# A change to a kernel

A Trainium2 kernel in Tile. Each change is traced through the code before it is run; then its result is given, and at the end why.

## The inputs

The reference program's inputs, by name, type and shape:

~~~text
L0_attn_x: float32 [8, 512, 128]
L0_attn_W_in: float32 [4, 128, 776]
L0_attn_conv_w: float32 [4, 512, 4]
L0_attn_conv_b: float32 [4, 512]
L0_attn_dt_bias: float32 [4, 8]
L0_attn_A_log: float32 [4, 8]
L0_attn_D: float32 [4, 8]
L0_attn_gate_norm_w: float32 [4, 256]
L0_attn_W_out: float32 [4, 256, 128]
L0_attn_block_norm_w: float32 [4, 128]
L0_attn_final_norm_w: float32 [128]
L0_ffn_norm_weight: float32 [128]
L0_ffn_router_w: float32 [8, 128]
L0_ffn_sw1: float32 [128, 512]
L0_ffn_sb1: float32 [512]
L0_ffn_sw2: float32 [512, 128]
L0_ffn_sb2: float32 [128]
L0_ffn_ew1: float32 [8, 128, 512]
L0_ffn_eb1: float32 [8, 512]
L0_ffn_ew2: float32 [8, 512, 128]
L0_ffn_eb2: float32 [8, 128]
L0_c: float32 [8, 128]
L0_wmod: float32 [128, 768]
~~~

## The kernel

This version passes the check below. Parts that the changes do not touch are left out, as marked.

~~~python
from contextlib import ExitStack
import concourse.bass as bass
import concourse.tile as tile
from concourse import mybir
from concourse._compat import with_exitstack
from concourse.masks import make_identity
F32 = mybir.dt.float32
I32 = mybir.dt.int32
AF = mybir.ActivationFunctionType
ALU = mybir.AluOpType
AX = mybir.AxisListType
PSUM = bass.MemoryType.PSUM
P = 128
Q = 128
HD = 32
GROUP = 2
TT = 256
LEAD = 4
XB = 5
LAGS = (0.0, 0.1, 0.2, 0.3, 0.0, 0.6, 0.9, 0.2, 1.2, -0.2, 1.5)
LOG1P = (
    0.99999997,
    -0.499994931,
    0.333190968,
    -0.248429818,
    0.191060051,
    -0.136632423,
    0.0782259104,
    -0.0295052133,
    0.0052326879,
)
@with_exitstack
def adaln_mamba_moe(
    ctx: ExitStack,
    tc: tile.TileContext,
    x: bass.AP,
    W_in: bass.AP,
    conv_w: bass.AP,
    conv_b: bass.AP,
    dt_bias: bass.AP,
    A_log: bass.AP,
    D: bass.AP,
    gate_w: bass.AP,
    W_out: bass.AP,
    block_w: bass.AP,
    final_w: bass.AP,
    ffn_w: bass.AP,
    router_w: bass.AP,
    sw1: bass.AP,
    sb1: bass.AP,
    sw2: bass.AP,
    sb2: bass.AP,
    ew1: bass.AP,
    eb1: bass.AP,
    ew2: bass.AP,
    eb2: bass.AP,
    c: bass.AP,
    wmod: bass.AP,
    out: bass.AP,
):
    nc = tc.nc
    B, L, DM = x.shape
    NL, _, NPROJ = W_in.shape
    DI = W_out.shape[1]
    NH = D.shape[1]
    E, _, FH = ew1.shape
    NC = L // Q
    NB = DI // P
    NX = NB + 2
    KT = conv_w.shape[2]
    HB = P // HD
    FK = FH // P
    DT0 = NPROJ - NH
    E1 = E + 1
    T = B * L
    ER = T
    NT = (2 * T + E * (TT - 1)) // TT
    RW = DM + 2
    batches = []
    for g in range(2, B // 2 + 1):
        n = NT if 2 * g == B else -(-(4 * g * L - E * (TT - 1)) // TT)
        batches.append((g, batches[-1][2] if batches else 0, n))
    const = ctx.enter_context(tc.tile_pool(name="const", bufs=1))
    stay = ctx.enter_context(tc.tile_pool(name="stay", bufs=B // 2))
    small = ctx.enter_context(tc.tile_pool(name="small", bufs=4))
    norm = ctx.enter_context(tc.tile_pool(name="norm", bufs=4))
    into = ctx.enter_context(tc.tile_pool(name="into", bufs=3))
    cT = const.tile([P, B], F32, name="cT")
    wm = const.tile([P, 6 * DM], F32, name="wm")
    bw = const.tile([P, NL + 1], F32, name="bw")
    nw = bw[:, NL:]
    gw = const.tile([P, NL, NB], F32, name="gw")
    cw = const.tile([P, NL, NX, KT], F32, name="cw")
    cbias = const.tile([P, NL, NX], F32, name="cbias")
    dtb = const.tile([P, NL, NH], F32, name="dtb")
    negA = const.tile([P, NL, NH], F32, name="negA")
    Dch = const.tile([P, NL, NB], F32, name="Dch")
    fw = const.tile([P, DM], F32, name="fw")
    hs = {}
    with nc.allow_non_contiguous_dma(reason="small parameters, laid out once"):
        nc.scalar.dma_start(cT, c.rearrange("b d -> d b"))
        nc.scalar.dma_start(wm, wmod)
        nc.gpsimd.dma_start(bw[:, :NL], block_w.rearrange("l p -> p l"))
        nc.gpsimd.dma_start(cw, conv_w.rearrange("l (k p) t -> p l k t", p=P))
        nc.gpsimd.dma_start(cbias, conv_b.rearrange("l (k p) -> p l k", p=P))
    ident = const.tile([P, P], F32, name="ident")
    make_identity(nc, ident)
    ones = const.tile([P, P], F32, name="ones")
    nc.gpsimd.memset(ones, 1.0)
    upto = const.tile([P, P], F32, name="upto")
    nc.gpsimd.affine_select(
        out=upto, in_=ones, pattern=[[1, P]], compare_op=ALU.is_ge, fill=0.0, base=0, channel_multiplier=-1
    )
    unread = const.tile([P, DM], F32, name="unread")
    mhalf = const.tile([P, 2 * NC], F32, name="mhalf")
    nc.gpsimd.memset(mhalf, -0.5)
    sc = const.tile([P, B], F32, name="sc")
    nc.scalar.activation(sc, cT, AF.Silu)
    scb = const.tile([P, B, P], F32, name="scb")
    nc.vector.tensor_copy(scb, sc.unsqueeze(2).to_broadcast([P, B, P]))
    def load_small():
        with nc.allow_non_contiguous_dma(reason="small parameters, laid out once"):
            nc.sync.dma_start(
                dtb.rearrange("p l h -> p (l h)"),
                dt_bias.rearrange("l h -> (l h)").partition_broadcast(P),
            )
            nc.sync.dma_start(
                negA.rearrange("p l h -> p (l h)"),
                A_log.rearrange("l h -> (l h)").partition_broadcast(P),
            )
            yield
            for q in range(HB):
                nc.sync.dma_start(
                    Dch[q * HD : (q + 1) * HD],
                    D.rearrange("l (k q) -> q l k", q=HB)[q].partition_broadcast(HD),
                )
            nc.sync.dma_start(gw, gate_w.rearrange("l (k p) -> p l k", p=P))
            yield
            nc.sync.dma_start(fw, final_w.partition_broadcast(P))
            nc.sync.dma_start(nw, ffn_w.unsqueeze(1))
    def step(gen):
        return gen is not None and next(gen, gen) is not gen
    def finish(gen):
        while step(gen):
            pass
    def rsqrt(dst, src, scale, eps):
        nc.gpsimd.tensor_scalar(dst, src, scale, eps, ALU.mult, ALU.add)
        nc.gpsimd.tensor_tensor(dst, dst, mhalf[:, : dst.shape[1]], ALU.pow)
    def squares(ht, ss):
        for s in range(NC):
            nc.scalar.activation(unread, ht[:, s, :], AF.Square, accum_out=ss[:, s : s + 1])
    def layernorm_mod(xt, scale, shift, ht, name, on_pool):
        st = small.tile([P, NC, 6], F32, tag="st", name=f"st{name}")
        mv = small.tile([P, NC, 2], F32, tag="mv", name=f"mv{name}")
        rs = small.tile([P, NC], F32, tag="rs", name=f"rs{name}")
        off = small.tile([P, G2], F32, tag="poff", name=f"off{name}")[:, :NC]
        for s in range(NC):
            nc.vector.bn_stats(st[:, s, :], xt[:, s, :])
        for s in range(NC):
            nc.vector.bn_aggr(mv[:, s, :], st[:, s, :])
        yield
        rsqrt(rs, mv[:, :, 1], 1.0, 1e-5)
        if on_pool:
            eng = nc.gpsimd
            for s in range(NC):
                eng.tensor_scalar(
                    ht[:, s, :], xt[:, s, :], mv[:, s, 0:1], rs[:, s : s + 1], ALU.subtract, ALU.mult
                )
        else:
            eng = nc.vector
            nc.gpsimd.tensor_mul(off, mv[:, :, 0], rs)
            nc.gpsimd.tensor_scalar_mul(off, off, -1.0)
            yield
            for s in range(NC):
# ... lines 175 to 181 left out
    def rms_transposed(b, eps, wcol, name, bank, pool, on_pool=False):
        ht = hs[b]
        ss = small.tile([P, NC], F32, tag="ss", name=f"ss{name}")
        squares(ht, ss)
        yield
        rs = small.tile([P, NC], F32, tag="rs", name=f"rr{name}")
        rsqrt(rs, ss, 1.0 / DM, eps)
        yield
        hn = norm.tile([P, NC, DM], F32, tag="hn", name=f"hn{name}")
        for s in range(NC):
            if on_pool:
                nc.gpsimd.tensor_scalar_mul(hn[:, s, :], ht[:, s, :], rs[:, s : s + 1])
            else:
                nc.scalar.activation(hn[:, s, :], ht[:, s, :], AF.Copy, scale=rs[:, s : s + 1])
# ... lines 196 to 199 left out
        hT = pool.tile([P, L], F32, tag="hT", name=f"hT{name}")
# ... lines 201 to 204 left out
    fp = ctx.enter_context(tc.tile_pool(name="fp", bufs=1))
    fx = ctx.enter_context(tc.tile_pool(name="fx", bufs=B // 2))
    frow = ctx.enter_context(tc.tile_pool(name="frow", bufs=2))
    f2 = ctx.enter_context(tc.tile_pool(name="f2", bufs=2))
    lists = ctx.enter_context(tc.tile_pool(name="lists", bufs=1, space=bass.MemoryType.DRAM))
    rwT = fp.tile([P, E], F32, name="rwT")
    b1 = fp.tile([P, E1, FK], F32, name="b1")
    b2 = fp.tile([P, DM], F32, name="b2")
    rank = fp.tile([P, E], F32, name="rank")
    below = fp.tile([P, P], F32, name="below")
    base = fp.tile([P, E], F32, name="base")
    tok = fp.tile([P, G2], F32, name="tok")
    blank = fp.tile([P, 2, RW], F32, name="blank")
    taken = [fp.tile([P, E], F32, name="taken0")]
    xg = lists.tile([E * ER + TT, RW], F32, name="xg")
    yg = lists.tile([2 * T + NT * TT, DM], F32, name="yg")
    mods = lists.tile([B, 4, DM], F32, name="mods")
    exact = dict(allow_small_or_imprecise_dtypes=True)
    nc.gpsimd.memset(taken[0], 0.0)
    nc.gpsimd.memset(blank, 0.0)
    nc.gpsimd.iota(blank[:, :, DM + 1], pattern=[[1, 2]], base=2 * T, channel_multiplier=2, **exact)
    def clear_lists():
        n = 2 * TT
        for k, r in enumerate(range(0, E * ER + TT, n)):
            n = min(n, E * ER + TT - r)
            nc.sync.dma_start(
                xg[r : r + n, :].rearrange("(n p s) w -> p n (s w)", p=P, s=2),
                blank.rearrange("p s w -> p (s w)").unsqueeze(1).to_broadcast([P, n // TT, 2 * RW]),
            )
            yield
    def prepare_experts(pool):
# ... lines 236 to 238 left out
        mod, mag = (pool.tile([P, NH, Q], F32, tag="dV", name=n)[:, :4, :DM] for n in ("mod", "mag"))
# ... lines 240 to 243 left out
        nc.vector.tensor_scalar(mag[:B, 2:, :], pv[:, 0:4:3, :], 0.0, 2.0, ALU.is_ge, ALU.mult)
        nc.gpsimd.iota(rank, pattern=[[-1, E]], base=E, channel_multiplier=0, **exact)
        nc.gpsimd.iota(base, pattern=[[ER, E]], base=0, channel_multiplier=0, **exact)
        yield
        nc.vector.tensor_scalar_max(mag[:B, :2, :], mag[:B, :2, :], 0.25)
        for k in range(2):
            nc.vector.scalar_tensor_tensor(
                mod[:B, 3 * k, :], mag[:B, 2 + k, :], -1.0, mag[:B, k, :], ALU.add, ALU.mult
            )
        nc.gpsimd.tensor_sub(below, upto, ident)
        nc.gpsimd.iota(tok, pattern=[[L, 2], [1, NC]], base=0, channel_multiplier=NC, **exact)
        yield
        nc.vector.tensor_mul(mod[:B, 0, :], mod[:B, 0, :], fw[:B])
# ... lines 257 to 265 left out
    hTx = {}
    sets = [(b, b + 1) for b in range(0, B, 2)]
    scratch = {"scb": scb.rearrange("p b q -> p (b q)"), "wm": wm}
    def carve(name, *dims):
        n = 1
        for d in dims:
            n *= d
        v, scratch[name] = scratch[name][:, :n], scratch[name][:, n:]
        return v if len(dims) == 1 else v.rearrange("p (a b) -> p a b", b=dims[1])
    def power(v, name):
        n = v.shape[1]
        y = small.tile([P, G2], F32, tag="py", name=f"py{name}")[:, :n]
        t = small.tile([P, G2], F32, tag="pt", name=f"pt{name}")[:, :n]
        nc.vector.tensor_single_scalar(t.bitcast(I32), v.bitcast(I32), 1, ALU.arith_shift_right)
        nc.vector.tensor_scalar(y.bitcast(I32), t.bitcast(I32), -1, 0x5F3759DF, ALU.mult, ALU.add)
        for _ in range(3):
            nc.vector.tensor_mul(t, y, y)
            nc.vector.scalar_tensor_tensor(t, t, -0.5, v, ALU.mult, ALU.mult)
            nc.vector.scalar_tensor_tensor(y, t, 1.5, y, ALU.add, ALU.mult)
        return y
    def one(engine, cost):
        return ((engine, cost),)
    def mean_squares(h, eps, name):
        n = h.shape[1]
        ss = small.tile([P, G2], F32, tag="pss", name=f"pss{name}")[:, :n]
        for j in range(n):
            if j % 2 == 0:
                yield one("ACT", 1.0), (), None
            nc.scalar.activation(unread, h[:, j, :], AF.Square, accum_out=ss[:, j : j + 1])
        yield one("DVE", 0.2), (), None
        v = small.tile([P, G2], F32, tag="pv", name=f"pv{name}")[:, :n]
        nc.vector.tensor_scalar(v, ss, 1.0 / DM, eps, ALU.mult, ALU.add)
        yield one("DVE", 2.2), (), None
        return power(v, name)
    def rejoin(g):
        seqs, early = sets[g], g < 2
        b0, n = seqs[0], len(seqs) * NC
        parts = [slice(i * NC, (i + 1) * NC) for i in range(len(seqs))]
        done = ("add", (NL - 1) * B * NC + seqs[-1] * NC + NC - 1)
        yield one("SP", 0.1), ((done, ("mods", g - 2)) if g > 1 else (done,)), None
        md = []
        for b in seqs:
            md.append(norm.tile([P, NC, DM], F32, tag="hn", name=f"md{b}"))
# ... lines 309 to 332 left out
        mv = small.tile([P, G2, 2], F32, tag="pmv", name=f"mvF{g}")[:, :n]
        for i in range(len(seqs)):
            yield one("DVE", 1.3), (), None
            st = small.tile([P, NC, 6], F32, tag="st", name=f"stF{g}_{i}")
# ... lines 337 to 341 left out
        v = small.tile([P, G2], F32, tag="pv", name=f"pvL{g}")[:, :n]
# ... lines 343 to 346 left out
        off = small.tile([P, G2], F32, tag="poff", name=f"off{g}")[:, :n]
# ... lines 348 to 354 left out
        for i, t in enumerate(parts):
            for k in (2, 1):
                yield one("DVE", 0.75), (), (("mods", g) if (i, k) == (len(parts) - 1, 1) else None)
                m = md[i][:, k, :].unsqueeze(1).to_broadcast([P, NC, DM])
                nc.vector.tensor_tensor(h[:, t, :], h[:, t, :], m, ALU.mult if k == 2 else ALU.add)
        rs = yield from mean_squares(h, 1e-8, f"G{g}")
        yield one("ACT", 0.4), (("sent", g - 2),), None
        rows = [frow.tile([P, G2, RW], F32, tag=f"row{c}", name=f"row{c}_{g}") for c in range(2)]
# ... lines 363 to 379 left out
        yield one("PE", 0.25 * n), (), ("routed", g), ("pr", g), None
        pr = pbank(f"pr{g}")
        for j in range(n):
            nc.tensor.matmul(
                pr[:, j * E : (j + 1) * E],
                hTx[b0 + j // NC][:, j % NC * P : (j % NC + 1) * P],
                rwT,
                start=True,
                stop=True,
            )
        def t3(tag):
            return f2.tile([P, G2, E], F32, tag=tag, name=f"{tag}{g}")[:, :n]
        def t2(tag):
            return f2.tile([P, G2], F32, tag=tag, name=f"{tag}{g}")[:, :n]
        def wide(col):
            return col.unsqueeze(2).to_broadcast([P, n, E])
        m = n * E
        yield one("ACT", 0.25), (), None, None, ("pr", g)
        p = t3("prob")
        nc.scalar.activation(p.rearrange("p s e -> p (s e)"), pr[:, :m], AF.Exp, scale=-1.0)
        yield one("DVE", 2.2), (), None
        rk = rank.unsqueeze(1).to_broadcast([P, n, E])
        nc.vector.tensor_scalar_add(p, p, 1.0)
        nc.vector.reciprocal(p, p)
        def first_largest(src, k):
            m, r, oh = t2(f"m{k}"), t2(f"r{k}"), t3(f"oh{k}")
            nc.vector.tensor_reduce(m, src, AX.X, ALU.max)
            nc.vector.tensor_tensor(oh, src, wide(m), ALU.is_equal)
            nc.vector.tensor_mul(oh, oh, rk)
            nc.vector.tensor_reduce(r, oh, AX.X, ALU.max)
            nc.vector.tensor_tensor(oh, oh, wide(r), ALU.is_equal)
            return m, oh
        m1, oh1 = first_largest(p, 1)
        yield one("DVE", 1.8), (), None
        rest = t3("rest")
        nc.vector.scalar_tensor_tensor(rest, oh1, -2.0, p, ALU.mult, ALU.add)
        m2, oh2 = first_largest(rest, 2)
        mx, before = t3("mx"), t3("before")
        nc.vector.tensor_add(mx, oh1, oh2)
        yield one("DVE", 2.5), ((("taken", g),) if g else ()), ("taken", g + 1)
        nc.vector.tensor_copy(before[:, 0, :], taken[g])
        nc.vector.tensor_copy(before[:, 1:, :], mx[:, : n - 1, :])
        src, w = before, 1
        while w < n:
            dst = t3(f"sum{w}")
            nc.vector.tensor_copy(dst[:, :w, :], src[:, :w, :])
            nc.vector.tensor_add(dst[:, w:, :], src[:, w:, :], src[:, : n - w, :])
            src, w = dst, 2 * w
        before = src
        taken.append(fp.tile([P, E], F32, name=f"taken{g + 1}"))
        nc.vector.tensor_add(taken[g + 1], before[:, n - 1, :], mx[:, n - 1, :])
        yield one("PE", 0.5), (), None, ("pos", g), None
        pp = pbank(f"pos{g}")
        nc.tensor.matmul(pp[:, :m], below, mx.rearrange("p s e -> p (s e)"), start=True, stop=False)
        nc.tensor.matmul(pp[:, :m], ones, before.rearrange("p s e -> p (s e)"), start=False, stop=True)
        yield one("DVE", 2.6), (), ("sorted", g), None, ("pos", g)
        den = t2("den")
        nc.vector.scalar_tensor_tensor(den, m1, 1e-6, m2, ALU.add, ALU.add)
        nc.vector.reciprocal(den, den)
        for c, w in enumerate((m1, m2)):
            nc.vector.tensor_mul(rows[c][:, :, DM], w, den)
        pos = rest
        nc.vector.tensor_add(
            pos, pp[:, :m].rearrange("p (s e) -> p s e", e=E), base.unsqueeze(1).to_broadcast([P, n, E])
        )
        for c, oh in enumerate((oh1, oh2)):
            nc.vector.tensor_mul(oh, oh, pos)
            ix = frow.tile([P, G2], mybir.dt.uint32, tag=f"ix{c}", name=f"ix{c}_{g}")[:, :n]
            at = t2(f"at{c}")
            nc.vector.tensor_reduce(at, oh, AX.X, ALU.add)
            nc.vector.tensor_copy(ix, at)
            for j in range(n):
                scatters.append((g, rows[c][:, j, :], ix[:, j : j + 1]))
    scatters = []
    def send():
        for g, seqs in enumerate(sets):
            for k in range(2 * NC * len(seqs)):
                last = k == 2 * NC * len(seqs) - 1
                yield one("POOL", 1.27), (("sorted", g),), ("sent", g) if last else None
                of, row, ix = scatters.pop(0)
                assert of == g
                i = scatter(xg, row, ix, "rows")
                tc.add_to_no_dep_group(f"rows{g}", i)
    def scatter(to, of, ix, group):
        i = nc.gpsimd.indirect_dma_start(
            out=to, out_offset=bass.IndirectOffsetOnAxis(ap=ix, axis=0), in_=of, in_offset=None
        )
        tc.declare_no_dep(i.ins, group=group, reason="the rows that they write are distinct")
        tc.add_to_no_dep_group(group, i.ins)
        return i.ins
    front = ctx.enter_context(ExitStack())
    xbp = front.enter_context(tc.tile_pool(name="xbp", bufs=XB, side="right"))
    psP = front.enter_context(tc.tile_pool(name="psP", bufs=3, space=PSUM))
    wip = front.enter_context(tc.tile_pool(name="wip", bufs=2, side="right"))
    spare, pools, pick = [], {"P": psP}, ["P"]
    def pbank(name):
        pool, tag = pools[pick[0]], "p"
        if spare:
            pool, tag = spare[0]
            spare.append(spare.pop(0))
        return pool.tile([P, 512], F32, tag=tag, name=name)
    ordered = {*tc.nc.engines} - {mybir.EngineType.Pool}
    accs, w12 = {}, []
    home = {b: g for g, seqs in enumerate(sets) for b in seqs}
    hds, phs, pes = {}, {}, {}
    def shared_products():
        for b in range(B + 1):
            for k in range(FK if b < B else 0):
                yield one("PE", 0.87), (("routed", home[b]), ("weights", 0)), ("ph", b, k), ("ph", b, k), None
                phs[b, k] = ph = pbank(f"phs{b}_{k}")
                nc.tensor.matmul(ph[:, :L], w12[0][:, k * P : (k + 1) * P], hTx[b], start=True, stop=True)
            for s in range(NC if b else 0):
                yield (
                    one("PE", 0.9),
                    (("hidden", b - 1),),
                    ("pe", b - 1) if s == NC - 1 else None,
                    ("pe", b - 1) if s == 0 else None,
                    None,
                )
                if s == 0:
                    hd, pes[b - 1] = hds.pop(b - 1), pbank(f"pes{b - 1}")
                for k in range(FK):
                    nc.tensor.matmul(
                        pes[b - 1][:, s * DM : (s + 1) * DM],
                        hd[:, k, s * P : (s + 1) * P],
                        w12[1][:, k * P : (k + 1) * P],
                        start=(k == 0),
                        stop=(k == FK - 1),
                    )
    def shared_copies():
        for b in range(B + 1):
            for k in range(FK if b < B else 0):
                needs = (("ph", b, k),)
                if k == 0 and b < XB:
                    needs = (("ph", b, k), ("out", (NL * B - XB + b + 1) * NC - 1))
                yield one("ACT", 0.69), needs, ("hidden", b) if k == FK - 1 else None, None, ("ph", b, k)
                if k == 0:
                    hds[b] = xbp.tile([P, NX, L], F32, tag="xbc", name=f"hds{b}")
                ph = phs.pop((b, k))
                nc.scalar.activation(hds[b][:, k, :], ph[:, :L], AF.Relu, bias=b1[:, E, k : k + 1])
            if b:
                yield one("ACT", 0.6), (("pe", b - 1),), None, None, ("pe", b - 1)
                accs[b - 1] = hp[(b - 1) // 2][:, (b - 1) % 2]
                nc.scalar.copy(accs[b - 1].rearrange("p s d -> p (s d)"), pes.pop(b - 1))
    tab, done = {}, []
    def tables(k):
        g, j0, j1 = batches[k]
        n = j1 - j0
        def wide(v):
            return v.unsqueeze(1).to_broadcast([P, n, E])
        def cols(name, *dims):
            return fc.tile([P, *dims], F32, name=f"{name}{k}")
        yield one("PE", 0.3), (("taken", g), ("done", k - 1)), None, ("pn", k), None
        pn = pbank(f"pn{k}")
        nc.tensor.matmul(pn[:, :E], ones, taken[g], start=True, stop=True)
        yield one("DVE", 4.0), (), None, None, ("pn", k)
        full, c, ends, starts, off = cols("full", E, ER // TT), *(cols(v, E) for v in ("c", "ends", "starts", "off"))
        nc.vector.tensor_tensor(
            full, pn[:, :E].unsqueeze(2).to_broadcast([P, E, ER // TT]), ahead[g == len(sets)], ALU.is_gt
        )
        nc.vector.tensor_reduce(c, full, AX.X, ALU.add)
        if k:
            nc.vector.tensor_sub(c, c, done[-1])
        nc.vector.tensor_copy(ends, c)
        for e in range(1, E):
            nc.vector.tensor_add(ends[:, e : e + 1], ends[:, e - 1 : e], c[:, e : e + 1])
        nc.vector.tensor_sub(starts, ends, c)
        if k:
            nc.vector.tensor_sub(off, starts, done[-1])
        else:
            off = starts
        yield one("DVE", 4.5), (), None
        mine, past = cols("mine", n, E), cols("past", n, E)
        nc.vector.tensor_tensor(past, tiles[:, :n], wide(ends), ALU.is_ge)
        nc.vector.tensor_tensor(mine, tiles[:, :n], wide(starts), ALU.is_ge)
        nc.vector.tensor_sub(mine, mine, past)
        at, ex, row = (cols(v, n) for v in ("at", "ex", "row"))
        nc.vector.tensor_reduce(ex, past, AX.X, ALU.add)
        nc.vector.tensor_tensor(past, tiles[:, :n], wide(off), ALU.subtract)
        nc.vector.tensor_mul(past, past, mine)
        nc.vector.tensor_reduce(at, past, AX.X, ALU.add)
        nc.vector.tensor_scalar_mul(row, ex, float(ER))
        nc.vector.scalar_tensor_tensor(row, at, float(TT), row, ALU.mult, ALU.add)
        nc.vector.tensor_scalar_min(ex, ex, float(E - 1))
        tab["to", k] = to = fc.tile([P, 2, n], mybir.dt.int32, name=f"to{k}")
        nc.vector.tensor_copy(to[:1, 0, :], ex[:1])
        nc.vector.tensor_copy(to[:1, 1, :], row[:1])
        tab["b1", k] = bs = cols("bs", n, FK)
        for f in range(FK):
            yield one("DVE", 0.2 + 0.025 * n), (), ("tab", k) if f == FK - 1 else None
            nc.vector.tensor_mul(past, mine, wide(b1[:, :E, f]))
            nc.vector.tensor_reduce(bs[:, :, f], past, AX.X, ALU.add)
        if g < len(sets):
            yield one("DVE", 0.7), (), ("done", k)
            nc.vector.tensor_scalar(off, starts, -1.0, float(n), ALU.mult, ALU.add)
# ... lines 575 to 582 left out
    def advance(h):
        h["next"] = next(h["of"], None)
    def stream(of, lag, serial, gives):
        due.update(gives)
        heads.append(dict(of=of, lag=lag, serial=serial, at=0.0))
        advance(heads[-1])
    def ring_of(take):
        for name in ("T",) if take[0] == "turn" else ("P", "D"):
            if name in rings:
                depth, held = rings[name]
                if len(held) < depth or held[-depth] in dropped:
                    return name
        return None
# ... lines 596 to 622 left out
    with ExitStack() as actx:
        wp = actx.enter_context(tc.tile_pool(name="wp", bufs=2))
        htp = actx.enter_context(tc.tile_pool(name="htp", bufs=4))
        szp = actx.enter_context(tc.tile_pool(name="szp", bufs=4))
        grp = actx.enter_context(tc.tile_pool(name="grp", bufs=3))
        wk = actx.enter_context(tc.tile_pool(name="wk", bufs=2))
        w3 = actx.enter_context(tc.tile_pool(name="w3", bufs=3))
        df = actx.enter_context(tc.tile_pool(name="df", bufs=6))
        rows = actx.enter_context(tc.tile_pool(name="rows", bufs=3, space=bass.MemoryType.DRAM))
        psX = actx.enter_context(tc.tile_pool(name="psX", bufs=1, space=PSUM))
        psY = actx.enter_context(tc.tile_pool(name="psY", bufs=2, space=PSUM))
        psO = actx.enter_context(tc.tile_pool(name="psO", bufs=2, space=PSUM))
        U = NL * B
        NI = U * NC
# ... lines 637 to 642 left out
        dV, Ms, xTs, xds, pg, py, st, gs, sqs, po = ({} for _ in range(10))
        def load_weights(l):
            Wi[l] = wip.tile([P, NPROJ], F32, tag="Wi", name=f"Wi{l}")
            nc.sync.dma_start(Wi[l], W_in[l])
            Wo[l] = wp.tile([P, NB, DM], F32, tag="Wo", name=f"Wo{l}")
            nc.sync.dma_start(Wo[l], W_out[l].rearrange("(k p) m -> p k m", p=P))
        def scale_weights(l):
            dg[l] = wp.tile([P, NB, P], F32, tag="dg", name=f"dg{l}")
            for k in range(NB):
                nc.gpsimd.tensor_scalar_mul(Wo[l][:, k, :], Wo[l][:, k, :], gw[:, l, k : k + 1])
                nc.gpsimd.tensor_scalar_mul(dg[l][:, k, :], ident, Dch[:, l, k : k + 1])
        def load_x(b):
            if b % 2 == 0:
                xp[b // 2] = fx.tile([P, 2, NC, DM], F32, tag="x", name=f"x{b}")
                hp[b // 2] = stay.tile([P, 2, NC, DM], F32, tag="h", name=f"h{b}")
            xs[b] = xp[b // 2][:, b % 2]
            nc.sync.dma_start(xs[b], x[b].rearrange("(s p) d -> p s d", p=P))
        def enter(b):
# ... lines 661 to 664 left out
            md = into.tile([P, 2, DM], F32, tag="md", name=f"mdA{b}")
# ... lines 666 to 672 left out
        def renorm_squares(u):
            ss[u] = small.tile([P, NC], F32, tag="ss", name=f"ss_{u}")
            squares(hs[u % B], ss[u])
        def renorm_rate(u):
            rss[u] = small.tile([P, NC], F32, tag="rs", name=f"rr_{u}")
            rsqrt(rss[u], ss.pop(u), 1.0 / DM, 1e-5)
        def renorm_scale(u):
            hns[u] = norm.tile([P, NC, DM], F32, tag="hn", name=f"hn_{u}")
            rs = rss.pop(u)
            for s in range(NC):
                nc.scalar.activation(hns[u][:, s, :], hs[u % B][:, s, :], AF.Copy, scale=rs[:, s : s + 1])
        def renorm_turn(u):
            l = u // B + 1
            hn = hns.pop(u)
            pt = pbank(f"pt_{u}")
            for s in range(NC):
                nc.tensor.transpose(pt[:, s * P : (s + 1) * P], hn[:, s, :], ident)
            hT[u + B] = htp.tile([P, L], F32, tag="hT", name=f"hT_{u}")
            nc.scalar.activation(hT[u + B], pt[:, :L], AF.Copy, scale=bw[:, l : l + 1])
        def project_x(v, k):
            l = v // B
            px[v, k] = pbank(f"px{v}_{k}")
            c0 = DI + k * P
            nc.tensor.matmul(px[v, k][:, :L], Wi[l][:, c0 : c0 + P], hT[v], start=True, stop=True)
        def project_z(v, k):
            l = v // B
            pz[v, k] = pbank(f"pz{v}_{k}")
            nc.tensor.matmul(pz[v, k][:, :L], Wi[l][:, k * P : (k + 1) * P], hT[v], start=True, stop=True)
        def conv_first(v, k):
            l = v // B
            if k == 0:
                xbc[v] = xbp.tile([P, NX, L], F32, tag="xbc", name=f"xbc{v}")
            nc.scalar.activation(
                xbc[v][:, k, :],
                px[v, k][:, :L],
                AF.Identity,
                bias=cbias[:, l, k : k + 1],
                scale=cw[:, l, k, KT - 1 : KT],
            )
        def conv_tap(v, k, d):
            l = v // B
            nc.vector.scalar_tensor_tensor(
                xbc[v][:, k, d:],
                px[v, k][:, : L - d],
                cw[:, l, k, KT - 1 - d : KT - d],
                xbc[v][:, k, d:],
                ALU.mult,
                ALU.add,
            )
        def silu(v, half):
            if half == 0:
                sz[v] = szp.tile([P, NB, L], F32, tag="sz", name=f"sz{v}")
            ks = slice(half * NX // 2, (half + 1) * NX // 2)
            nc.scalar.activation(xbc[v][:, ks, :], xbc[v][:, ks, :], AF.Silu)
            nc.scalar.activation(sz[v][:, half, :], pz.pop((v, half))[:, :L], AF.Silu)
        def project_dt(v, inside):
            l = v // B
            pdt[v] = pp = (last_po[0][:, 260 : 260 + n]) if inside else pbank(f"pdt{v}")[:, :n]
            for s in range(NC):
                nc.tensor.matmul(
                    pp[:, s * NH : (s + 1) * NH],
                    hT[v][:, s * P : (s + 1) * P],
                    Wi[l][:, DT0:],
                    start=True,
                    stop=True,
                    skip_group_check=True,
                )
        def dt_bias_add(v):
            l = v // B
            g, bi = divmod(v, GROUP)
            if bi == 0:
                vs[g] = grp.tile([P, GROUP, n], F32, tag="v", name=f"v{g}")
            nc.vector.tensor_add(
                vs[g][:, bi, :].rearrange("p (s h) -> p s h", h=NH),
                pdt.pop(v).rearrange("p (s h) -> p s h", h=NH),
                dtb[:, l, :].unsqueeze(1).to_broadcast([P, NC, NH]),
            )
        def softplus_exp(g):
            us[g] = u = grp.tile([P, GROUP * n], F32, tag="u", name=f"u{g}")
            nc.scalar.activation(u, vs[g].rearrange("p g n -> p (g n)"), AF.Abs)
            nc.scalar.activation(u, u, AF.Exp, scale=-1.0)
        def softplus_log(g, to, ks):
            u, m = us[g], GROUP * n
            for k in ks:
                if k == len(LOG1P) - 1:
                    nc.vector.tensor_scalar_mul(to, u, LOG1P[k])
                else:
                    nc.vector.scalar_tensor_tensor(to, ts[g], LOG1P[k], u, ALU.add, ALU.mult)
                ts[g] = to
        def softplus_end(g):
# ... lines 763 to 767 left out
            aa[g] = grp.tile([P, m], F32, tag="a", name=f"a{g}")
# ... lines 769 to 773 left out
            dts[g] = grp.tile([P, 2, m], F32, tag="dt", name=f"dt{g}")
            nc.vector.tensor_copy(dts[g][:, 0, :], u)
        def temp(g):
            return last_po[0][:, 320 : 320 + GROUP * n]
        def softplus_log_a(g):
            softplus_log(g, temp(g), range(8, 4, -1))
        def softplus_log_b(g):
            softplus_log(g, temp(g), range(4, -1, -1))
        def softplus_log_ab(g):
            softplus_log(g, temp(g), range(8, -1, -1))
        def softplus_all(g):
            softplus_log(g, pbank(f"sp{g}")[:, : GROUP * n], range(8, -1, -1))
            softplus_end(g)
        def sums_a(g):
            m = GROUP * n
            a = aa.pop(g)
            pcs[g] = pc = pbank(f"pc{g}")
            nc.tensor.matmul(pc[:, :m], upto, a, start=True, stop=True)
            nc.tensor.matmul(pc[:, m : 2 * m], ones, a, start=True, stop=True)
            nc.tensor.matmul(pc[:m, 2 * m : 2 * m + Q], a, upto, start=True, stop=True)
        def sums_b(g):
            m = GROUP * n
            pc = pcs.pop(g)
            cums[g] = grp.tile([P, m], F32, tag="cum", name=f"cum{g}")
            nc.vector.tensor_copy(cums[g], pc[:, :m])
            edec[g] = ed = grp.tile([P, 2, m], F32, tag="edec", name=f"edec{g}")
            nc.vector.tensor_tensor(ed[:, 0, :], pc[:, m : 2 * m], cums[g], ALU.subtract)
            ct = wk.tile([P, 2, Q], F32, tag="ct", name=f"ct{g}")
# ... lines 802 to 805 left out
            crow[g] = rows.tile([2, m, Q], F32, tag="crow", name=f"crow{g}")
            nc.sync.dma_start(crow[g].rearrange("k n q -> n k q"), ct[:m])
            if g >= (U - LEAD) // GROUP:
                ncum[g] = carve("scb", m)
                nc.vector.tensor_scalar_mul(ncum[g], cums[g], -1.0)
            nc.gpsimd.tensor_mul(dts[g][:, 1, :], dts[g][:, 0, :], ed[:, 0, :])
        def where(i):
            u, s = divmod(i, NC)
            g, bi = divmod(u, GROUP)
            return u, s, g, bi * n + s * NH
        def decay_rows(i):
            u, s, g, h0 = where(i)
            dV[i] = df.tile([P, NH, Q], F32, tag="dV", name=f"dV{i}")
            nc.sync.dma_start(dV[i], crow[g][0, h0 : h0 + NH, :].partition_broadcast(P))
            if s == 1:
                ecum[u] = wk.tile([P, NB, NC - 1, Q], F32, tag="ecum", name=f"ecum{u}")
# ... lines 822 to 828 left out
        def whole(i):
            return NH if i < NI - LEAD * NC + 3 else NH // 2
        def decay_diff(i):
            u, s, g, h0 = where(i)
            w = whole(i)
            nc.gpsimd.tensor_tensor(
                dV[i][:, :w],
                dV[i][:, :w],
                cums[g][:, h0 : h0 + w].unsqueeze(2).to_broadcast([P, w, Q]),
                ALU.subtract,
            )
        def decay_mask(i):
            nc.gpsimd.affine_select(
                out=dV[i],
                in_=dV[i],
                pattern=[[0, NH], [1, Q]],
                compare_op=ALU.is_ge,
                fill=-1e30,
                base=0,
                channel_multiplier=-1,
            )
        def decay_exp(i):
            u, s, g, h0 = where(i)
            w = whole(i)
            nc.scalar.activation(dV[i][:, :w], dV[i][:, :w], AF.Exp)
            for h in range(w, NH):
                nc.scalar.activation(dV[i][:, h, :], dV[i][:, h, :], AF.Exp, bias=ncum[g][:, h0 + h : h0 + h + 1])
        def item_slice(i):
            s = i % NC
            return slice(s * Q, (s + 1) * Q)
        def ptx(i):
            if i not in px3:
                px3[i] = psX.tile([P, 512], F32, tag="x", name=f"ptx{i}")
            return px3[i]
        def transposes(i):
            u, s, g, h0 = where(i)
            t = item_slice(i)
            w = DI if s == NC - 1 else DI + P
            pt = ptx(i)
            px3.pop(i)
            for k in range(w // P):
                nc.tensor.transpose(pt[:, k * P : (k + 1) * P], xbc[u][:, k, t], ident)
            turned[i] = pt[:, :w]
        def transposed(i):
            pt = turned.pop(i)
            xTs[i] = w3.tile([P, DI + P], F32, tag="xT", name=f"xT{i}")
            nc.scalar.copy(xTs[i][:, : pt.shape[1]], pt)
        def weigh(i):
            u, s, g, h0 = where(i)
            xv = xTs[i][:, :DI].rearrange("p (h d) -> p h d", d=HD)
            w = 2 if s < NC - 1 else 1
            xds[i] = w3.tile([P, 2, NH, HD], F32, tag="xd", name=f"xd{i}")
            nc.gpsimd.tensor_mul(
                xds[i][:, :w],
                xv.unsqueeze(1).to_broadcast([P, w, NH, HD]),
                dts[g][:, :w, h0 : h0 + NH].unsqueeze(3).to_broadcast([P, w, NH, HD]),
            )
        def gram(i):
            u, s, g, h0 = where(i)
            t = item_slice(i)
            pg[i] = ptx(i + 1)[:, DI + P :]
            nc.tensor.matmul(pg[i], xbc[u][:, NB, t], xbc[u][:, NB + 1, t], start=True, stop=True)
        def mix(i):
            Ms[i] = dV.pop(i)
            nc.vector.tensor_mul(Ms[i], Ms[i], pg.pop(i).unsqueeze(1).to_broadcast([P, NH, Q]))
        def state_out(i):
            u, s, g, h0 = where(i)
            t = item_slice(i)
            py[i] = psY.tile([P, 2 * NB, Q], F32, tag="y", name=f"py{i}")
# ... lines 898 to 917 left out
        def state_decay(i):
            u, s, g, h0 = where(i)
            if s == NC - 1:
                return
            st[i] = wk.tile([P, DI], F32, tag="st", name=f"st{i}")
            if s:
                nc.gpsimd.tensor_mul(
                    st[i].rearrange("p (h d) -> p h d", d=HD),
                    st[i - 1].rearrange("p (h d) -> p h d", d=HD),
                    edec[g][:, 1, h0 : h0 + NH].unsqueeze(2).to_broadcast([P, NH, HD]),
                )
        def state_next(i):
            u, s, g, h0 = where(i)
            if s:
                nc.vector.tensor_mul(py[i][:, :NB, :], py[i][:, :NB, :], ecum[u][:, :, s - 1, :])
            if s == NC - 1:
                return
            new = py[i][:, NB:, :].rearrange("p k q -> p (k q)")
            if s == 0:
                nc.scalar.copy(st[i], new)
            else:
                nc.vector.tensor_add(st[i], st[i], new)
# ... lines 940 to 963 left out
        def gate(i):
            u, s, g, h0 = where(i)
            gs[i] = wk.tile([P, NB, Q], F32, tag="g", name=f"g{i}")
            nc.vector.tensor_mul(gs[i], py.pop(i)[:, :NB, :], sz[u][:, :, item_slice(i)])
        def square(i):
            sqs[i] = wk.tile([P, NB, Q], F32, tag="sq", name=f"sq{i}")
            nc.scalar.activation(sqs[i], gs[i], AF.Square)
        def project_out(i):
# ... lines 972 to 974 left out
            if c == 0:
                po[i // 2] = psO.tile([P, 512], F32, tag="o", name=f"po{i}")
# ... lines 977 to 986 left out
        def out_scale(i):
            if i % 2:
                rs = small.tile([P, 2], F32, tag="rg", name=f"rg{i}")
                nc.vector.tensor_scalar(rs, po[i // 2][:, 2 * DM : 2 * DM + 2], 1.0 / DI, 1e-5, ALU.mult, ALU.add)
                po[i // 2] = po[i // 2], rs
        def out_power(i):
            if i % 2:
                rs = po[i // 2][1]
                nc.gpsimd.tensor_tensor(rs, rs, mhalf[:, 0:2], ALU.pow)
        def out_add(i):
            if i % 2:
                pp, rs = po.pop(i // 2)
                for c in range(2):
                    b, s = i // NC % B, i % NC - 1 + c
                    nc.vector.scalar_tensor_tensor(
                        hs[b][:, s, :], pp[:, c * DM : (c + 1) * DM], rs[:, c : c + 1], hs[b][:, s, :], ALU.mult, ALU.add
                    )
        def item(i):
            return 0 <= i < NI
        def unit(v):
            return 0 <= v < U
# ... lines 1008 to 1032 left out
        EARLY = 9
        three = ((psP, "p"), (psY, "y"), (psO, "o"))
        spare.extend((*three, *three, three[0]))
        TAIL = NI - NC * LEAD
        for t in range(-NC * LEAD - EARLY, TAIL):
# ... lines 1038 to 1059 left out
            u, s = divmod(t, NC)
            def later(w):
                return unit(w) and w + B < U
            if item(t + 4):
# ... lines 1064 to 1068 left out
            if j == 2 and unit(v - 1):
                silu(v - 1, 0)
            if s == 0 and later(u - 2):
                renorm_squares(u - 2)
            if s == 1 and later(u - 2):
                renorm_scale(u - 2)
            if j == 0 and v >= B and unit(v):
# ... lines 1076 to 1102 left out
            if item(t + 3):
                decay_diff(t + 3)
                decay_mask(t + 3)
            if s == 0 and later(u - 2):
                renorm_rate(u - 2)
            if unit(vc):
# ... lines 1109 to 1116 left out
            for key in list(gens):
                if not step(gens[key]):
                    del gens[key]
            if s == 0 and later(u - 3):
                renorm_turn(u - 3)
            stage("sums", p)
# ... lines 1123 to 1134 left out
        def piece(chain, fn, needs=(), gives=None, take=None, drop=None):
            lanes[chain[0][0]].append((chain, needs, gives, take, drop, fn))
        def expert_weights():
            for k, w in enumerate((sw1, sw2.rearrange("(k p) o -> p k o", p=P))):
                w12.append(wip.tile([P, NPROJ], F32, tag="Wi", name=f"ws{k}")[:, :FH])
                dst = w12[k] if k == 0 else w12[k].rearrange("p (k o) -> p k o", o=DM)
                nc.sync.dma_start(dst, w)
        def taps():
            for d in range(1, KT):
                conv_tap(last, NX - 1, d)
# ... lines 1145 to 1194 left out
                piece(
                    one("POOL", 2.14),
                    lambda: (decay_diff(t + 3), decay_mask(t + 3)),
                    (("dV", t + 3), ("rows", 0) if t + 3 >= (last - 1) * NC else ("exp", t)),
                    ("diff", t + 3),
                )
            if t == TAIL:
                piece(one("DVE", 2.3), taps, (), ("taps", 0))
            if item(t - 2):
                late = 1 if t % 2 else 0
                piece(one("DVE", 0.15 * late), lambda: out_scale(t - 2), (("po", t - 2),), ("scale", t - 2))
                piece(one("POOL", 0.7 * late), lambda: out_power(t - 2), (("scale", t - 2),), ("rate", t - 2))
            if t == TAIL:
                piece(one("DVE", 0.7), lambda: softplus_end(last // GROUP), (), ("dt", 0))
            if t == TAIL + 1:
                piece(one("PE", 0.4), lambda: sums_a(last // GROUP), (("dt", 0),), ("sums", 0), "pc", None)
                piece(one("ACT", 1.4), lambda: sums_b(last // GROUP), (("sums", 0),), ("rows", 0), None, "pc")
            if t in (TAIL + 1, TAIL + 2):
                k = t - TAIL - 1
                piece(one("PE", 0.86), lambda: project_z(last, k), (), ("pz", k), ("pz", k), None)
            if t == TAIL + 4:
                piece(one("ACT", 0.0), expert_weights, (("pz", 1),), ("weights", 0))
        def lane(pieces):
            for *head, fn in pieces:
                yield tuple(head)
                fn()
        for t in range(TAIL, NI + 4):
            tail_slot(t)
        for v in lanes.values():
            stream(lane(v), 0.0, False, [x[2] for x in v if x[2]])
        scan = list(heads)
        for g in range(len(sets)):
            gives = [("routed", g), ("taken", g + 1), ("sorted", g)]
            stream(rejoin(g), LAGS[g], True, gives + [("mods", g)])
        stream(send(), LAGS[4], False, [("sent", g) for g in range(len(sets))])
        gives = [("pe", b) for b in range(B)] + [("ph", b, k) for b in range(B) for k in range(FK)]
        stream(shared_products(), LAGS[5], False, gives)
        stream(shared_copies(), LAGS[6], False, [("hidden", b) for b in range(B)])
        fixed.close()
        with tc.manual_schedule(engines=ordered):
            arrange(scan)
    fc = ctx.enter_context(tc.tile_pool(name="fc", bufs=1))
    fh = ctx.enter_context(tc.tile_pool(name="fh", bufs=2))
    fw3_bufs = 4
    fw3 = ctx.enter_context(tc.tile_pool(name="fw3", bufs=fw3_bufs))
    psT = ctx.enter_context(tc.tile_pool(name="psT", bufs=2, space=PSUM))
    psD = ctx.enter_context(tc.tile_pool(name="psD", bufs=3, space=PSUM))
    pools["D"], rings["D"] = psD, (3, [])
    rings["T"] = (2, [])
    ahead = [fc.tile([P, E, ER // TT], F32, name=f"ahead{k}") for k in range(2)]
    tiles = fc.tile([P, NT, E], F32, name="tiles")
    for k in range(2):
        nc.gpsimd.iota(ahead[k], pattern=[[0, E], [TT, ER // TT]], base=0 if k else TT - 1, channel_multiplier=0, **exact)
    nc.gpsimd.iota(tiles, pattern=[[1, NT], [0, E]], base=0, channel_multiplier=0, **exact)
    gbs = {}
    fgb = ctx.enter_context(tc.tile_pool(name="fgb", bufs=B))
    def fold(b):
        gbs[b] = fgb.tile([P, DM], F32, tag="gb", name=f"gb{b}")
        nc.sync.dma_start(gbs[b], mods[b, 3].partition_broadcast(P))
        yield
        nc.vector.tensor_add(accs[b], accs[b], b2.unsqueeze(1).to_broadcast([P, NC, DM]))
        yield
        nc.vector.tensor_mul(accs[b], accs[b], gbs[b].unsqueeze(1).to_broadcast([P, NC, DM]))
        yield
        nc.vector.tensor_add(xs[b], xs[b], accs[b])
    xts, w1x, w2x, b2x, rows_in, hdx, pts, pxs, ys = ({} for _ in range(9))
    def stage_of(j):
        for k, (g, j0, j1) in enumerate(batches):
            if j < j1:
                return k, g, j - j0
    def fetch(j):
        k, g, i = stage_of(j)
        to = tab["to", k]
        e = nc.sync.value_load(to[:1, 0, i : i + 1], min_val=0, max_val=E - 1)
        r = nc.sync.value_load(to[:1, 1, i : i + 1], min_val=0, max_val=E * ER)
        w1x[j] = fw3.tile([P, FH], F32, tag="w1", name=f"w1_{j}")
        nc.sync.dma_start(w1x[j], ew1[bass.ds(e, 1)].rearrange("o d h -> d (o h)"))
        w2x[j] = fw3.tile([P, FK, DM], F32, tag="w2", name=f"w2_{j}")
        nc.sync.dma_start(w2x[j], ew2[bass.ds(e, 1)].rearrange("o (k p) d -> p (o k) d", p=P))
        b2x[j] = fw3.tile([P, DM], F32, tag="b2", name=f"b2_{j}")
        nc.sync.dma_start(b2x[j], eb2[bass.ds(e, 1)].rearrange("o d -> (o d)").partition_broadcast(P))
        def rest():
            rows_in[j] = fw3.tile([P, 2, RW], F32, tag="rows", name=f"rows{j}")
            i = nc.sync.dma_start(rows_in[j], xg[bass.ds(r, TT), :].rearrange("(p s) w -> p s w", s=2))
            for later in range(g, len(sets)):
                tc.declare_no_dep(i.ins, group=f"rows{later}", reason="full tiles hold rows of earlier sets alone")
            tc.add_to_no_dep_group("rows", i.ins)
        return rest
    def turn(j):
        pts[j] = pt = psT.tile([P, 2, P], F32, tag="t", name=f"pt{j}")
        for s in range(2):
            nc.tensor.transpose(pt[:, s, :], rows_in[j][:, s, :DM], ident)
    def turned_copy(j):
        xts[j] = fh.tile([P, TT], F32, tag="xt", name=f"xt{j}")
        nc.scalar.activation(xts[j], pts.pop(j).rearrange("p s t -> p (s t)"), AF.Copy, scale=nw)
    def hidden_product(j, half):
        if half == 0:
            hdx[j] = fh.tile([P, FK, TT], F32, tag="hd", name=f"hd{j}")
        pxs[j, half] = ph = pbank(f"ph{j}_{half}").rearrange("p (k t) -> p k t", t=TT)
        for i in range(FK // 2):
            k = half * FK // 2 + i
            nc.tensor.matmul(ph[:, i, :], w1x[j][:, k * P : (k + 1) * P], xts[j], start=True, stop=True)
    def hidden_relu(j, half):
        at, _, local = stage_of(j)
        ph = pxs.pop((j, half))
        for i in range(FK // 2):
            k = half * FK // 2 + i
            bias = tab["b1", at][:, local, k : k + 1]
            if half:
                nc.vector.tensor_scalar(hdx[j][:, k, :], ph[:, i, :], bias, 0.0, ALU.add, ALU.max)
            else:
                nc.scalar.activation(hdx[j][:, k, :], ph[:, i, :], AF.Relu, bias=bias)
    def combine(j):
        hd, w2 = hdx.pop(j), w2x.pop(j)
        pts["pe", j] = pe = pbank(f"pe{j}")[:, : 2 * DM].rearrange("p (s d) -> p s d", s=2)
        for s in range(2):
            for k in range(FK):
                nc.tensor.matmul(
                    pe[:, s, :], hd[:, k, s * P : (s + 1) * P], w2[:, k, :], start=(k == 0), stop=(k == FK - 1)
                )
    def weigh_results(j):
        rows, pe = rows_in.pop(j), pts.pop(("pe", j))
        ix = fh.tile([P, 2], mybir.dt.uint32, tag="ix", name=f"ix_{j}")
        own = fh.tile([P, 2], F32, tag="own", name=f"own{j}")
        nc.vector.tensor_scalar(own, rows[:, :, DM + 1], float(2 * T), float(j * TT), ALU.is_ge, ALU.mult)
        nc.vector.tensor_add(ix, own, rows[:, :, DM + 1])
        y = fh.tile([P, 2, DM], F32, tag="y", name=f"y{j}")
        nc.vector.tensor_add(y, pe, b2x.pop(j).unsqueeze(1).to_broadcast([P, 2, DM]))
        for s in range(2):
            nc.vector.tensor_scalar_mul(y[:, s, :], y[:, s, :], rows[:, s, DM : DM + 1])
        ys[j] = y, ix
    def send_results(j):
        y, ix = ys.pop(j)
        for s in range(2):
            scatter(yg, y[:, s, :], ix[:, s : s + 1], "results")
    J0 = batches[-1][1]
    def early_fetches():
        for j in range(J0):
            k, g, _ = stage_of(j)
            yield one("SP", 1.8), (("tab", k), *((("y", j - fw3_bufs),) if j >= fw3_bufs else ())), None
            rest = fetch(j)
            yield (("SP", 0.2), (f"rows{j % 4}", 2.5)), (("sent", g - 1),), ("rows", j)
            rest()
    def early_products():
        def turned(j):
            if j < J0:
                yield one("PE", 0.45), (("rows", j),), ("pt", j), ("turn", j), None
                turn(j)
        def hid(j):
            for half in range(2 if j < J0 else 0):
                yield one("PE", 0.95), (("xt", j),), ("tph", j, half), ("phx", j, half), None
                hidden_product(j, half)
        yield from turned(0)
        yield from turned(1)
        yield from hid(0)
        for j in range(J0):
            yield from hid(j + 1)
            yield from turned(j + 2)
            yield one("PE", 1.8), (("hd", j, 0), ("hd", j, 1)), ("tpe", j), ("pex", j), None
            combine(j)
    def early_halves(half):
        for j in range(J0):
            if half == 0:
                yield one("ACT", 0.5), (("pt", j),), ("xt", j), None, ("turn", j)
                turned_copy(j)
            yield one("DVE" if half else "ACT", 0.95), (("tph", j, half),), ("hd", j, half), None, ("phx", j, half)
            hidden_relu(j, half)
    def early_results():
        for j in range(J0):
            yield one("DVE", 1.4), (("tpe", j), *((("out", "y", j - 2),) if j > 1 else ())), ("y", j), None, ("pex", j)
            weigh_results(j)
    def early_sends():
        for j in range(J0):
            yield one("POOL", 2.6), (("y", j),), ("out", "y", j)
            send_results(j)
    for k in range(len(batches)):
        last = k == len(batches) - 1
        gives = [("tab", k)] + [("done", k)] * (not last)
        stream(tables(k), LAGS[7], True, gives)
# ... lines 1374 to 1380 left out
    stream(early_sends(), LAGS[10], False, [("out", "y", j) for j in range(J0)])
    with tc.manual_schedule(engines=ordered):
        arrange(heads)
    def hidden(j):
        pick[0] = "P"
        for half in range(2):
            hidden_product(j, half)
            hidden_relu(j, half)
    with tc.manual_schedule(engines=ordered):
# ... lines 1390 to 1414 left out
        for b in range(B):
            both = xbp.tile([P, NX, L], F32, tag="xbc", name=f"y{b}") if b % 2 == 0 else both
# ... lines 1417 to 1433 left out
_INS = [
# ... lines 1435 to 1458 left out
def kernel(**inputs):
    import numpy as _np
    import concourse.bacc as _bacc
    import concourse.tile as _tile
    from concourse import mybir as _mybir
    from concourse.bass_utils import run_bass_kernel_spmd as _run
    nc = _bacc.Bacc("TRN2", target_bir_lowering=False, num_devices=1)
    arrays, args = {}, []
    for name in _INS:
        a = _np.ascontiguousarray(inputs[name])
        arrays[f"in_{name}_dram"] = a
        args.append(
            nc.dram_tensor(f"in_{name}_dram", a.shape, _mybir.dt.from_np(a.dtype), kind="ExternalInput").ap()
        )
    shape = inputs["L0_attn_x"].shape
    args.append(nc.dram_tensor("out_0_dram", shape, _mybir.dt.float32, kind="ExternalOutput").ap())
# ... lines 1475 to 1479 left out
~~~

## The check

Each version is built for the chip and then run in the instruction-level simulator with its race detector on. The run must end, and the outputs must be finite and agree with the reference within bounds. A version can fail by a data race, a semaphore race, a deadlock, NaN or inf, wrong values, a read of memory that it has not written, or a refusal by the build. The simulator fills memory that was never written with NaN and refuses most reads of bytes that still belong to an earlier tile. Tile gives a tile its slot at its first write; tiles of one tag take their slots in the order in which the code first writes them, while other ready work may be reordered; a deadlock over slots is found when the kernel is built.

## Change 1, to the kernel above

~~~diff
--- before.py
+++ after.py
@@ -1276,7 +1276,7 @@
         def rest():
             rows_in[j] = fw3.tile([P, 2, RW], F32, tag="rows", name=f"rows{j}")
             i = nc.sync.dma_start(rows_in[j], xg[bass.ds(r, TT), :].rearrange("(p s) w -> p s w", s=2))
-            for later in range(g, len(sets)):
+            for later in range(0, len(sets)):
                 tc.declare_no_dep(i.ins, group=f"rows{later}", reason="full tiles hold rows of earlier sets alone")
             tc.add_to_no_dep_group("rows", i.ins)
         return rest
~~~

### Trace

1. The diff has one hunk. In `rest()` inside `fetch(j)`, `range(g, len(sets))` becomes `range(0, len(sets))`. It touches the no-dependency declarations of one DMA: the SP read of `xg[bass.ds(r, TT), :]` into `rows_in[j]` (pool `fw3`, tag "rows", 4 slots). The groups named are `rows0` to `rows{S-1}`, with S = `len(sets)`. No shape, slot, bank or index changes.

2. Who writes the bytes that are read? There are two writers of `xg`. `clear_lists` writes blanks with `nc.sync.dma_start(xg[r : r + n, :]...)`, which belongs to no printed group, so its dependency stands. `send()` calls `scatter(xg, row, ix, "rows")`, an indirect DMA on the Pool queue, and then `tc.add_to_no_dep_group(f"rows{g}", i)`. Each scatter is therefore a member of "rows" and of the group of its own set.

3. What did the old range remove? `batches` starts at g = 2 and ends at g = S (`range(2, B // 2 + 1)`). Taking S = 4 as an illustration:
   - Batch 0 (g = 2) waived `rows2` and `rows3` and kept `rows0` and `rows1`.
   - Batch 1 (g = 3) waived `rows3` alone.
   - Batch 2 (g = 4) ran `range(4, 4)`, which is empty, and kept every scatter as a predecessor.

   The reason text, "full tiles hold rows of earlier sets alone", matches this: rows of sets below g are the ones the tile needs.

4. What does the new range remove? For every j the loop visits 0 to S-1. Batch 0 also loses `rows0` and `rows1`, which are the sets its tiles contain. The last batch loses all S groups. Could membership of "rows" still hold a dependency? The read only joins "rows" through `add_to_no_dep_group("rows", i.ins)`. That lets scatters, which declare group "rows", ignore the read. It adds no wait to the read.

5. Does the `yield` before `rest()` supply the order? It reads `(("sent", g - 1),), ("rows", j)`. That need is met when `send()` has issued its last scatter of set g-1 in the tracing program, so it fixes where the read is placed. `arrange` is left out, but the tuple is a Python key and no printed line attaches a semaphore to it. The read is on SP and the scatter on Pool. The Trainium skill's page on DMA: Bandwidth & Descriptors says that nothing orders DMAs across the 16 engines, and that a DMA which reads what an earlier one wrote needs a wait on that one's completion semaphore. The place in the tracing program is therefore not enough.

6. Does another wait order it transitively? On SP, `fetch` first does `value_load(to[:1, ...])`, which waits for the DVE copies into `to`. Those follow `taken[g]`, which is computed from `mx` and `before` ahead of the scatters of set g-1; their data never passes through `xg`. For j = 0 to 3 there is no earlier `fw3` tile whose slot is waited for. For j = 4 the slot of j = 0 waits for `weigh_results(0)`, a consumer of an earlier read and not of a scatter.

7. Could reuse of the `frow` slots carry it? `row0`, `row1` and the index tiles have `bufs=2`, so set 2 writing its rows waits for set 0's scatters to finish reading, and set 3 waits for set 1's. Such a wait on ACT or DVE might reach SP through `to` for an old set in some batches. It cannot cover the last set: no set S exists to take the slots of set S-1. The final batch is built from `taken[S]` and must read rows of set S-1. Its calls lie in the omitted lines around 1390 to 1414, but they come after the printed early streams, and the `fetch` they would use is this one. An unseen barrier there is not assumed.

8. Does the opposite direction matter? The scatters already declare "rows" against reads, and the addresses of later sets lie beyond the full tiles, so write-after-read is unchanged. The `yg` traffic uses group "results" and is untouched.

9. What would the values be? `xg` was blanked, so an early read finds zeros and a dump index rather than NaN. Rows could then be missed and the output wrong. Slots and the builder's cycle check see fewer edges, so no deadlock is added.

10. Weighing: the read-after-write edge from the row scatters to the tile reads is gone, and the printed lines replace it only with a place in the tracing program, which orders nothing between the two DMA queues. The race detector should report unordered accesses to `xg` in DRAM before any value comparison. Stale rows are possible on some schedules, while the missing order exists on all of them. The forecast is a data race.

Verdict before the run: it fails with a data race (chance of passing: 6 in 100).

### Result

The version failed with a data race.

~~~text
RaceCondition: Single-core race (core 0)
READ(xg_124) without proper synchronization with prior op WRITE(xg_124) that updates DMASW3_49 to 48, but this READ only waited on DMASW3_49 >= 32. Both are SDMA packets (numbered per (queue, engine) ring, over the whole run, in the order their producers registered them): prior is packet #19 on SWDGE queue 0 (qPoolDynamic) engine 3; current is packets on HWDGE queue of SP (qSPDynamicHW) engines 0,1,2,3,4,5,6,7,8,9,10,11,12,13,14,15 (#512 on engine 0): different DMA queues, and nothing but a waited semaphore orders packets across queues. Remedy: wait the earlier DMA's semaphore before issuing t [cut]
Prior Instruction I-9659 :  PL DMACopy wait:S[DVE_49]>=1604 out=[dt.float32@xg_124_set:[[130, 33024], [1, 130]]] in=[dt.float32@row0_1_9403_set:[[1040, 128], [1, 130]], dt.uint32@ix0_1_9629_set:[[8, 128], [1, 1]], R[Pool_last_index_9657]] queue=qPoolDynamic mode=Copy oob_is_err=True cce_op=AluOpType.bypass single_packet=False ant_dge_precooked=False  update:S[DMASW3_49]+=16
Current Instruction I-9948 :  SP DMACopy wait:S[DMAHW2_49]>=1024 out=[dt.float32@rows1_9947_set:[[260, 128], [1, 260]], R64[SP_bcreg0_lo:SP_bcreg0_hi]] in=[dt.float32@xg_124_set:R[SP_tmp_15629][[260, 128], [1, 260]], R64[SP_bcreg0_lo:SP_bcreg0_hi]] queue=qSPDynamicHW mode=Copy oob_is_err=True cce_op=AluOpType.bypass single_packet=False ant_dge_precooked=True  update:S[DMAHW2_49]+=16
~~~

## Why change 1 failed

Another version passed the same check. Against the failing version:

~~~diff
--- before.py
+++ after.py
@@ -77,7 +77,7 @@
     NT = (2 * T + E * (TT - 1)) // TT
     RW = DM + 2
     batches = []
-    for g in range(2, B // 2 + 1):
+    for g in (B // 2 - 1, B // 2):
         n = NT if 2 * g == B else -(-(4 * g * L - E * (TT - 1)) // TT)
         batches.append((g, batches[-1][2] if batches else 0, n))
     const = ctx.enter_context(tc.tile_pool(name="const", bufs=1))
@@ -461,6 +461,7 @@
                 i = scatter(xg, row, ix, "rows")
                 tc.add_to_no_dep_group(f"rows{g}", i)
     def scatter(to, of, ix, group):
+        nc.gpsimd.nop()
         i = nc.gpsimd.indirect_dma_start(
             out=to, out_offset=bass.IndirectOffsetOnAxis(ap=ix, axis=0), in_=of, in_offset=None
         )
@@ -478,7 +479,7 @@
             pool, tag = spare[0]
             spare.append(spare.pop(0))
         return pool.tile([P, 512], F32, tag=tag, name=name)
-    ordered = {*tc.nc.engines} - {mybir.EngineType.Pool}
+    ordered = {*tc.nc.engines}
     accs, w12 = {}, []
     home = {b: g for g, seqs in enumerate(sets) for b in seqs}
     hds, phs, pes = {}, {}, {}
@@ -1276,7 +1277,7 @@
         def rest():
             rows_in[j] = fw3.tile([P, 2, RW], F32, tag="rows", name=f"rows{j}")
             i = nc.sync.dma_start(rows_in[j], xg[bass.ds(r, TT), :].rearrange("(p s) w -> p s w", s=2))
-            for later in range(0, len(sets)):
+            for later in range(g, len(sets)):
                 tc.declare_no_dep(i.ins, group=f"rows{later}", reason="full tiles hold rows of earlier sets alone")
             tc.add_to_no_dep_group("rows", i.ins)
         return rest
~~~

The SP read of `rows1` takes a tile of `xg` while a Pool row scatter of set 1 (`row0_1`, `ix0_1`) need not have landed. The scatter I-9659 brings `DMASW3_49` to 48. The read I-9948 has waited only for >= 32, one increment of 16 short.

The cause is `for later in range(0, len(sets))`. `send()` puts each scatter in `rows{g}`, and the new loop declares the read independent of all those groups, `rows1` included. With `range(g, len(sets))` and `batches` starting at g = 2, every tile read kept `rows0` and `rows1`, so Tile emitted the wait. The need `("sent", g - 1)` only places `rest()` in the schedule and attaches no semaphore. Why 32 was already waited for is not printed.

The rule is in the message ("nothing but a waited semaphore orders packets across queues") and in the Trainium skill's page on DMA: Bandwidth & Descriptors, which tells a reader to wait on the earlier DMA's completion semaphore.

The fourth hunk's return to `range(g, len(sets))` restores the edge: a cure, not a silenced check. A chip could be harmed: the read could fetch the blanks of `clear_lists` in place of rows and so lose tokens. That is not run.

The trace in hindsight. The forecast was right, and by the true cause. Step 4 decided it: batch 0 "also loses `rows0` and `rows1`, which are the sets its tiles contain". The message names just that kind of pair, a set 1 scatter and the read for j = 1. Step 5 rightly denied that `("sent", g - 1)` is a wait. 

Step 7 rested in part on the left-out lines of the final phase and put the sure case in the last set; the reported pair is earlier, so that case was not needed. Whatever indirect waits reached SP by the j = 1 read, they covered `DMASW3_49` only to 32. Step 9's blank rows are not run.

To carry over. When a change widens the groups given to `declare_no_dep`, list which writers' bytes the access really uses and find a semaphore wait for each; a place in a hand-made schedule does not order DMAs on two queues.
